# A change to a kernel

A Trainium2 kernel in raw Bass. Each change is traced through the code before it is run; then its result is given, and at the end why.

## The inputs

From the reference program:

~~~python
kernel_name = 'mk_vit_tower_postln_d2_tok_img1024_r4_68bce4'
~~~

The reference program's inputs, by name, type and shape:

~~~text
x: float32 [16, 3, 96, 96]
L0_tok_W: float32 [768, 256]
L0_tok_b: float32 [256]
L0_attn_Wq: float32 [256, 256]
L0_attn_Wk: float32 [256, 256]
L0_attn_Wv: float32 [256, 256]
L0_attn_Wo: float32 [256, 256]
L0_attn_bo: float32 [256]
L0_attn_rel_emb: float32 [32, 16]
L0_ffn_gate_w: bfloat16 [32, 256]
L0_ffn_bias: float32 [32]
L0_ffn_W1: bfloat16 [32, 256, 128]
L0_ffn_W3: bfloat16 [32, 256, 128]
L0_ffn_W2: bfloat16 [32, 128, 256]
L0_ffn_sw1: bfloat16 [128, 256]
L0_ffn_sw3: bfloat16 [128, 256]
L0_ffn_sw2: bfloat16 [256, 128]
L1_attn_w_qkv: float32 [768, 256]
L1_attn_w_out: float32 [256, 256]
L1_attn_b_out: float32 [256]
L1_ffn_phi_w: float32 [2048, 256]
L1_ffn_phi_b: float32 [2048]
L1_ffn_expert_w: float32 [64, 256, 256]
L1_ffn_expert_b: float32 [64, 256]
~~~

## The kernel

This version passes the check below. Parts that the changes do not touch are left out, as marked.

~~~python
from contextlib import ExitStack
import concourse.bass as bass
from concourse import mybir
ALU = mybir.AluOpType
ACT = mybir.ActivationFunctionType
AX = mybir.AxisListType
F32 = mybir.dt.float32
F16 = mybir.dt.float16
BF16 = mybir.dt.bfloat16
U32 = mybir.dt.uint32
P = 128
NIMG, SEQ = 16, 36
TOK = NIMG * SEQ
D = 256
KD = D // P
TILES = -(-TOK // P)
TPAD = TILES * P
LAST = TOK - (TILES - 1) * P
HEADS, DH = 16, 16
HH = HEADS // KD
GROUP = NIMG // 2
GT = GROUP * SEQ
SLOT = 64
PAIRS = NIMG // 2
PATCH_K = 768 // P
NEXP, TOPK, CAP = 32, 4, 256
CHUNKS = [(0, 256), (256, TOK - 256)]
SE, SP = 64, 32
NP_ = SE * SP
NPT = NP_ // P
HALF = NP_ // 2
EPS = 1e-5
SCALE = DH ** -0.5
MOE_W = 2 * KD * P + D
MOE_CHUNK = 3
PARTS = 4
MOE_LAG = 4
PHI_AT = (3, 6, 9, 12)
BIAS_AT = 10
UNITS = 2 * (NEXP + 1)
EW_SLOTS = 32
C_SCALE = 1024.0
W_SCALE = 256.0
SPLIT = ((0, 0), (0, 1), (1, 0))
EW_DMA = 2
BUCKETS = 32
CF = {}
CB = {}
# ... lines 49 to 53 left out
CF_W = _at
# ... lines 55 to 58 left out
CB_W = _at + _at % 2
class Chain:
    def __init__(self, eng, sem):
        self.eng, self.sem, self.n = eng, sem, 0
    def mark(self, ins):
        ins.then_inc(self.sem, 1)
        self.n += 1
        return self.n
    def need(self, n):
        self.eng.wait_ge(self.sem, n)
    def link(self, ins):
        self.need(self.mark(ins))
def build(nc, a, out):
    ctx = ExitStack()
    with ctx:
        def sb(name, shape, dt=F32):
            return ctx.enter_context(nc.sbuf_tensor("sb_" + name, shape, dt))
        def sem(name):
            return ctx.enter_context(nc.semaphore(name))
        bank = [ctx.enter_context(nc.psum_tensor(f"bank{i}", [P, 512], F32)) for i in range(8)]
# ... lines 79 to 95 left out
        stats = sb("stats", [P, 8, 6])
# ... lines 97 to 105 left out
        def carve(at, *shape):
            n = 1
            for s in shape:
                n *= s
            v = r1[:, at:at + n]
            assert at + n <= R1, (at, shape)
            if len(shape) > 1:
                names = "abcdef"[:len(shape)]
                v = v.rearrange("p (" + " ".join(names) + ") -> p " + " ".join(names),
                                **{x: s for x, s in zip(names[1:], shape[1:])})
            return v
        patches = carve(0, PATCH_K, TOK)
        tokw = carve(PATCH_K * TOK, PATCH_K, D)
        BD = carve(0, 4, GROUP, HH, SEQ)
        at = 4 * GROUP * HH * SEQ
# ... lines 121 to 129 left out
        PT = carve(at, 2, HEADS // 2, 2, SEQ); at += 2 * HEADS * SEQ
        sm0 = carve(at, 3, 3, HEADS); at += 9 * HEADS
        at = low
# ... lines 133 to 136 left out
        at = 0
# ... lines 138 to 152 left out
        at = 0
        L = carve(at, TILES, NP_); at += TILES * NP_
        Eb = carve(at, 3, HALF)
        Dp = carve(at + 3 * HALF, 3 * HALF).bitcast(F16).rearrange("p (b j n) -> p b j n", b=3, j=2)
        CT = carve(at, 2 * NPT * P).bitcast(F16).rearrange("p (b j n t) -> p b j n t", b=2, j=2, n=NPT)
        at += 2 * NPT * P
        ebr = [None, carve(at, NPT // 2, D)]; at += NPT // 2 * D
# ... lines 160 to 162 left out
        ebr[0] = carve(at, NPT // 2, D); at += NPT // 2 * D
        smD = carve(at, 2, 2, HALF // SP); at += 4 * HALF // SP
        smC = carve(at, TILES, 3, SP); at += 3 * TILES * SP
        Xs = Yt
        AW_SLOTS, PHI_SLOTS, BIAS_SLOTS = 6, NP_ // D, NP_ // (KD * D)
        LOW = EW_SLOTS - PHI_SLOTS - BIAS_SLOTS - BIAS_SLOTS // 2
        HALF_BIAS = EW_SLOTS - PHI_SLOTS - BIAS_SLOTS // 2
        def slot_floats(e0, e1):
            return ew[:, e0:e1].rearrange("p a b c -> p (a b c)")
# ... lines 172 to 176 left out
        FIRST = LOW + PHI_SLOTS + AW_SLOTS
        AGAIN = FIRST + EW_SLOTS - LOW
        def expert_at(e, n=1):
            if e < LOW:
                return ew[:, e:e + n]
            if e < LOW + PHI_SLOTS:
                return phi_slots[:, e - LOW:e - LOW + n]
            if e < FIRST:
                return aw[:, e - LOW - PHI_SLOTS:e - LOW - PHI_SLOTS + n]
            if e < AGAIN:
                return ew[:, e - FIRST + LOW:e - FIRST + LOW + n]
            return ew[:, e - AGAIN:e - AGAIN + n]
        gT_dram = nc.dram_tensor("gT_scratch", [NEXP, TOK], F32, kind="Internal").ap()
        S = {}
        def s(name):
            if name not in S:
                S[name] = sem(name)
            return S[name]
# ... lines 195 to 201 left out
        ld_eb = [sem(f"ld_eb{i}") for i in range(2)]
# ... lines 203 to 213 left out
        def tiles(t):
            return P if t < TILES - 1 else LAST
        def rows(b, t):
            return bank[b + t // 2][:, (t % 2) * D:(t % 2 + 1) * D]
        def piece(g, dh):
            return dh * 2 + g
        @block.sync
        def _(sp):
# ... lines 222 to 253 left out
            def load_experts(e0, e1):
                for e in range(e0, e1, EW_DMA):
                    i = e // EW_DMA
                    if i >= len(ld_ew):
                        sp.wait_ge(ld_ew[i % len(ld_ew)], 16)
                    sp.dma_start(expert_at(e, EW_DMA).rearrange("p n k h -> p (n k) h"),
                                 ewd[:, e:e + EW_DMA].rearrange("p n k h -> p (n k) h")).then_inc(ld_ew[i % len(ld_ew)], 16)
            def slot_bias(hf):
                for j in range(4):
                    sp.dma_start(ebr[hf][32 * j:32 * j + 32].rearrange("p n d -> p (n d)"),
                                 a["expert_b"][j, hf * NPT // 2 * D:(hf + 1) * NPT // 2 * D]
                                 .partition_broadcast(32)).then_inc(ld_eb[hf], 16)
            sp.dma_start(phib[0:96, :], a["phi_b"].partition_broadcast(96)).then_inc(s("ld_phib"), 16)
            load_experts(0, LOW)
# ... lines 268 to 276 left out
            for n in range(2, NPT):
                e = AGAIN + 4 * (n - 2)
                if e < SE:
                    sp.wait_ge(s("yt_mm"), n - 1)
                    load_experts(e, min(e + 4, SE))
            outs = 0
# ... lines 283 to 289 left out
        def _(pe):
            mm = nc.tensor.matmul
            def proj(b, w, g, dh, src=hT):
                for k in range(KD):
                    m = mm(bank[b][:, 0:GT], aw[:, w, k, dh * P:(dh + 1) * P], src[:, k, g * GT:(g + 1) * GT],
                           start=(k == 0), stop=(k == KD - 1))
                return m
            def values(w, b, signal, first=0):
                for j in range(2):
                    for k in range(KD):
                        m = mm(bank[first + b][:, j * D:(j + 1) * D],
                               xTi[:, k, 4 * b + 2 * j:4 * b + 2 * j + 2, :].rearrange("p i t -> p (i t)"),
                               aw[:, w, k, :], start=(k == 0), stop=(k == KD - 1), skip_group_check=True)
                m.then_inc(s(signal), 1)
            def out_proj(w, signal):
                for t in range(TILES):
                    for k in range(KD):
                        m = mm(rows(0, t), oT[:, k, t * P:(t + 1) * P], aw[:, w, k, :],
                               start=(k == 0), stop=(k == KD - 1), skip_group_check=True)
                    m.then_inc(s(signal), 1)
            def turn(base):
                for t in range(TILES):
                    pe.wait_ge(s("ln_ok"), base + t + 1)
                    for dh in range(KD):
                        to = bank[3 + dh][:, t * P:(t + 1) * P] if t < 4 else bank[5 + dh][:, 0:P]
                        m = nc.tensor.transpose(to, h[:, t, dh * P:(dh + 1) * P], ident)
                m.then_inc(s("lnT_mm"), 1)
# ... lines 317 to 371 left out
            def turn0(i):
                pe.wait_ge(s("p_ok"), i + 1)
                if i == 0:
                    pe.wait_ge(s("v_sb_a"), 4)
                    pe.wait_ge(s("v_sb_d"), 4)
                if i >= 1:
                    pe.wait_ge(s("pt_ok"), i)
                for hp in range(HEADS // 2):
                    m = nc.tensor.transpose(bank[4 + hp // 4][:, (hp % 4) * P:(hp % 4 + 1) * P],
                                            Pb[:, i % 2, hp].rearrange("p a b -> p (a b)"), ident)
                m.then_inc(s("tr_mm"), 1)
            def apply0(i):
                pe.wait_ge(s("pt_ok"), i + 1)
                if i >= 2:
                    pe.wait_ge(s("oT_ok"), i - 1)
                for im in range(2):
                    for hp in range(HEADS // 2):
                        m = mm(bank[6 + i % 2][32 * (hp % 4):32 * (hp % 4) + 32,
                                              (hp // 4) * 2 * SEQ + im * SEQ:(hp // 4) * 2 * SEQ + (im + 1) * SEQ],
                               Vbd[:, 2 * i + im, hp, :], PT[:, i % 2, hp, im, :],
                               start=True, stop=True, skip_group_check=True)
                m.then_inc(s("av_mm"), 1)
# ... lines 394 to 421 left out
            def queue_places():
                pe.wait_ge(s("mask_ok"), 1)
                for t in range(TILES):
                    for j in range(t + 1):
                        m = mm(bank[7][:, t * NEXP:(t + 1) * NEXP], cbv["before" if j == t else "ones"],
                               maskb[:, j, :], start=(j == 0), stop=(j == t), skip_group_check=True)
                m.then_inc(s("pos_mm"), 1)
            def turn_gates():
                pe.wait_ge(s("g_ok"), 1)
                for t in range(TILES):
                    b, o = (7, t * P) if t < 4 else (0, 0)
                    m = nc.tensor.transpose(bank[b][0:NEXP, o:o + P], rsc[:, 5, t, :], ident)
                m.then_inc(s("gT_mm"), 1)
            def up(u):
                e, ch = u // 2, u % 2
                t0, n = CHUNKS[ch]
                pe.wait_ge(ld_moe[e // MOE_CHUNK], 16)
                if u >= 2:
# ... lines 440 to 449 left out
            def down(u):
                e, ch = u // 2, u % 2
                t0, n = CHUNKS[ch]
                pe.wait_ge(s("parts_ok"), u + 1)
                if u == 0:
# ... lines 455 to 528 left out
            pe.wait_ge(s("phib_ok"), 1)
            def logits(u):
                hf, t = u // TILES, u % TILES
                for q in range(2):
                    n = 2 * u + q
                    if n >= 4:
                        pe.wait_ge(s("l_sb"), n - 3)
                    o = hf * HALF + q * 512
                    mm(bank[n % 4][:, :], cbv["ones"][0:96], phib3[0:96, o:o + 512], start=True, stop=False)
                    for k in range(KD):
                        for i, j in SPLIT:
                            m = mm(bank[n % 4][:, :], (xhi, xlo)[i][:, k, t * P:(t + 1) * P],
                                   phip[:, j, k, o:o + 512], start=False, stop=(k == KD - 1 and i == 1))
                    m.then_inc(s("l_mm"), 1)
            def gather(u):
                hf, t = u // TILES, u % TILES
                pe.wait_ge(s("dl_ok"), u + 1)
                if u == 0:
                    pe.wait_ge(s("hl_ok"), 1)
                if u == TILES:
                    pe.wait_ge(s("xt_sb"), 4)
                k = tiles(t)
                for n in range(8):
                    for i, j in SPLIT:
                        m = mm(bank[4 + n // 2][:, (n % 2) * D:(n % 2 + 1) * D],
                               Dp[0:k, u % 3, i, n * P:(n + 1) * P], hp[0:k, t, j, :],
                               start=(t == 0 and n % 2 == 0 and i + j == 0), stop=(t == TILES - 1 and i == 1),
                               skip_group_check=True)
                m.then_inc(s("xt_mm"), 1)
            def slots_in(n):
                pe.wait_ge(s("xtan"), n + 1)
                if n >= 2:
                    pe.wait_ge(s("xtT_sb"), n - 1)
                for k in range(KD):
                    m = nc.tensor.transpose(bank[n % 2][:, k * P:(k + 1) * P], Xs[:, n, k * P:(k + 1) * P], ident)
                m.then_inc(s("xtT_mm"), 1)
            def slots_out(n):
                pe.wait_ge(s("xtT_sb"), n + 1)
                if n >= 2:
                    pe.wait_ge(s("yt_sb"), n - 1)
                for e in range(4 * n, 4 * n + 4, EW_DMA):
                    i = e // EW_DMA
                    pe.wait_ge(ld_ew[i % len(ld_ew)], 16 * (i // len(ld_ew) + 1))
                for k in range(KD):
                    for j in range(4):
                        e = 4 * n + j
                        m = mm(bank[2 + n % 2][32 * j:32 * j + 32, 0:D], XTt[:, n % 2, k, 32 * j:32 * j + 32],
                               expert_at(e)[:, 0, k, :], start=(k == 0), stop=(k == KD - 1), skip_group_check=True)
                m.then_inc(s("yt_mm"), 1)
            def turn_weights(t):
                if t == 0:
                    pe.wait_ge(s("xt_sb"), 8)
                pe.wait_ge(s("nC"), t + 1)
                for b in range(4):
                    if t >= 1:
                        pe.wait_ge(s("ct_lo"), 4 * (t - 1) + b + 1)
                    for q in range(4):
                        n = 4 * b + q
                        m = nc.tensor.transpose(bank[4 + b][:, q * P:(q + 1) * P], L[:, t, n * P:(n + 1) * P], ident)
                    m.then_inc(s("ct_mm"), 1)
            def combine(t):
                pe.wait_ge(s("ct_sb"), 4 * (t + 1))
                pe.wait_ge(s("ct_lo"), 4 * (t + 1))
                if t == 0:
                    pe.wait_ge(s("yh_ok"), NPT)
                    pe.wait_ge(s("yl_ok"), NPT)
                    pe.wait_ge(s("yt_sb"), NPT)
                    pe.wait_ge(s("xtT_sb"), NPT)
                if t >= 2:
                    pe.wait_ge(s("y_sb"), t - 1)
                k = tiles(t)
                for n in range(NPT):
                    for i, j in SPLIT:
                        m = mm(bank[t % 2][0:k, 0:D], CT[:, t % 2, i, n, 0:k], Yp[:, n, j, :],
                               start=(n == 0 and i + j == 0), stop=(n == NPT - 1 and i == 1))
                m.then_inc(s("y_mm"), 1)
            def slots(n0, n1):
                for n in range(n0, n1 + 1):
                    if n < n1:
                        slots_in(n)
                    if n > n0:
                        slots_out(n - 1)
            for u in range(2 * TILES + 3):
                if u < 2 * TILES:
                    logits(u)
                if u >= 3:
                    gather(u - 3)
            pe.wait_ge(s("l_sb"), 4 * TILES)
            slots(0, NPT // 2)
            turn_weights(0)
            slots(NPT // 2, NPT)
            for t in range(1, TILES + 1):
                if t < TILES:
                    turn_weights(t)
                combine(t - 1)
        @block.scalar
        def _(act):
            A = nc.scalar.activation
            def scaled_copies(to, src):
                for hd in range(HH):
                    m = A(to[:, :, hd, :], src, ACT.Copy, scale=c["head"][:, hd:hd + 1])
                return m
            def values_evac(b, im, signal, first=0):
                v = bank[first + b][64 * im:64 * im + 64, :].rearrange("p (j h a d) -> p j h a d", j=2, a=2, d=DH)
                for par in range(2):
                    to = Vbd[64 * par:64 * par + 64, 4 * b:4 * b + 4].rearrange("p (j i) h d -> p j i h d", i=2)
                    m = A(to[:, :, im, :, DH * par:DH * par + DH], v[:, :, :, par, :], ACT.Copy)
                m.then_inc(s(signal), 1)
            def std(n, width):
                act.wait_ge(s("var_ok"), n)
                A(ln[:, 1, 0:width], ln[:, 0, 0:width], ACT.Sqrt).then_inc(s("std_ok"), 1)
# ... lines 640 to 659 left out
            def evac_pt(i):
                act.wait_ge(s("tr_mm"), i + 1)
                if i >= 2:
                    act.wait_ge(s("av_mm"), i - 1)
                for b in range(2):
                    m = A(PT[:, i % 2, 4 * b:4 * b + 4],
                          bank[4 + b][:, :].rearrange("p (h i q) -> p h i q", h=4, i=2)[:, :, :, 0:SEQ], ACT.Copy)
                m.then_inc(s("pt_ok"), 1)
# ... lines 668 to 681 left out
            def unit(u):
                return u % 2, CHUNKS[u % 2][1]
            def silu(u):
                act.wait_ge(s("ab_mm"), u + 1)
                if u >= 2:
                    act.wait_ge(s("p1_ok"), u - 1)
                A(act_s[:, u % 2, 0:unit(u)[1]], bank[3 + 2 * (u % 2)][:, 0:unit(u)[1]], ACT.Silu)\
                    .then_inc(s("silu_ok"), 1)
            def high(u):
                act.wait_ge(s("m_ok"), u + 1)
                if u >= PARTS:
                    act.wait_ge(s("w2_used"), u - PARTS + 1)
                n = unit(u)[1]
                A(parts[:, u % PARTS, 0, 0:n], act_m[:, u % 3, 0:n], ACT.Copy).then_inc(s("hi_ok"), 1)
            def middle(u):
                act.wait_ge(s("rest_ok"), u + 1)
                n = unit(u)[1]
                A(parts[:, u % PARTS, 1, 0:n], act_r[:, u % 2, 0:n], ACT.Copy).then_inc(s("mid_ok"), 1)
# ... lines 700 to 714 left out
            def plain1(u):
                src = Qs[:, 1, u, :].rearrange("p (i t) -> p i t", i=GROUP)
                scaled_copies(BD[:, 2 * u + 1], src).then_inc(s("q1a_ok"), 1)
# ... lines 718 to 753 left out
            A(hp[:, :, 0, :], h[:, :, :], ACT.Copy).then_inc(s("hh_ok"), 1)
            def exp_c(t):
                act.wait_ge(s("sC"), t + 1)
                A(L[:, t, :], L[:, t, :], ACT.Exp).then_inc(s("eC"), 1)
            def slots_tanh(n):
                if n % 8 == 0:
                    act.wait_ge(s("xln"), n // 8 + 1)
                i = n % 8
                A(Xs[:, n, :], Xs[:, n, :], ACT.Tanh, bias=ln[:, 4, i:i + 1], scale=ln[:, 2, i:i + 1])\
                    .then_inc(s("xtan"), 1)
            def slots_turned(n):
                act.wait_ge(s("xtT_mm"), n + 1)
                if n >= 2:
                    act.wait_ge(s("yt_mm"), n - 1)
                A(XTt[:, n % 2].rearrange("p a b -> p (a b)"), bank[n % 2][:, 0:D], ACT.Copy).then_inc(s("xtT_sb"), 1)
            def slots_high(n):
                act.wait_ge(s("yt_sb"), n + 1)
                A(Yp[:, n, 0, :], ebr[n // (NPT // 2)][:, n % (NPT // 2), :], ACT.Copy).then_inc(s("yh_ok"), 1)
            def slots(hf):
                n0 = hf * NPT // 2
                for n in range(n0 - 2, n0 + NPT // 2 + 2):
                    if n0 <= n < n0 + NPT // 2:
                        slots_turned(n)
                    if n + 2 < n0 + NPT // 2:
                        slots_tanh(n + 2)
                    if n - 2 >= n0:
                        slots_high(n - 2)
            def slots_std(hf):
                act.wait_ge(s("xvar"), hf + 1)
                A(ln[:, 1, 0:8], ln[:, 0, 0:8], ACT.Sqrt).then_inc(s("xstd"), 1)
            def weights_turned(t):
                for b in range(4):
                    act.wait_ge(s("ct_mm"), 4 * t + b + 1)
                    if t >= 2 and b == 0:
                        act.wait_ge(s("y_mm"), t - 1)
                    A(CT[:, t % 2, 0, 4 * b:4 * b + 4].rearrange("p a b -> p (a b)"), bank[4 + b][:, :],
                      ACT.Copy, scale=C_SCALE).then_inc(s("ct_sb"), 1)
            def logits_out(u):
                hf, t = u // TILES, u % TILES
                for q in range(2):
                    o = hf * HALF + q * 512
                    act.wait_ge(s("l_mm"), 2 * u + q + 1)
                    A(L[:, t, o:o + 512], bank[(2 * u + q) % 4][:, :], ACT.Copy, scale=1.0 / W_SCALE)\
                        .then_inc(s("l_sb"), 1)
            def exp_d(u):
                act.wait_ge(s("sD"), u + 1)
                A(Eb[:, u % 3, :], Eb[:, u % 3, :], ACT.Exp).then_inc(s("eD"), 1)
            def high_d(u):
                act.wait_ge(s("nD"), u + 1)
                if u >= 3:
                    act.wait_ge(s("xt_mm"), u - 2)
                A(Dp[:, u % 3, 0, :], Eb[:, u % 3, :], ACT.Copy, scale=C_SCALE).then_inc(s("dh_ok"), 1)
            for u in range(2 * TILES + 2):
                if u < 2 * TILES:
                    logits_out(u)
                if 1 <= u <= 2 * TILES:
                    exp_d(u - 1)
                if u >= 2:
                    high_d(u - 2)
            slots_std(0)
            slots(0)
            exp_c(0)
            exp_c(1)
            weights_turned(0)
            slots_std(1)
            slots(1)
            for t in range(1, TILES):
                if t + 1 < TILES:
                    exp_c(t + 1)
                weights_turned(t)
            std(4, TILES)
        @block.vector
        def _(dve):
            V = nc.vector
            ch = Chain(dve, s("dve_chain"))
            link = ch.link
            def layernorm(n0, signal, counts, k_last):
                added = []
                for b in range(3):
                    dve.wait_ge(s(signal), counts[b])
                    w, k = (2, P) if b < 2 else (1, k_last)
                    added.append(ch.mark(V.tensor_tensor(
                        h[0:k, 2 * b:2 * b + w, :], bank[b][0:k, 0:w * D].rearrange("p (t d) -> p t d", t=w),
                        h[0:k, 2 * b:2 * b + w, :], ALU.add)))
                    if b:
                        statistics(2 * b - 2, 2, added[b - 1])
                statistics(TILES - 1, 1, added[2])
                for t in range(TILES):
                    m = V.bn_aggr(mv[:, t, :], stats[:, t, :])
                link(m)
                rstd(n0, TILES, "var_ok", "std_ok")
                for t in range(TILES):
                    V.tensor_scalar(h[:, t, :], h[:, t, :], mv[:, t, 0:1], ln[:, 2, t:t + 1], ALU.subtract,
                                    ALU.mult).then_inc(s("ln_ok"), 1)
            def turned(n):
                dve.wait_ge(s("lnT_mm"), n)
                V.tensor_copy(hT[:, 1, 0:4 * P], bank[4][:, :])
                V.tensor_copy(hT[:, 1, 4 * P:TPAD], bank[6][:, 0:P]).then_inc(s("lnT_sb"), 1)
            def low_rows(n):
                dve.wait_ge(s("lnT_mm"), n)
                for dh in range(KD):
                    dve.wait_ge(s("xhi_ok"), (n - 1) + dh + 1)
                    V.tensor_tensor(xlo[:, dh, 0:4 * P], bank[3 + dh][:, :], xhi[:, dh, 0:4 * P], ALU.subtract)
                    V.tensor_tensor(xlo[:, dh, 4 * P:TPAD], bank[5 + dh][:, 0:P], xhi[:, dh, 4 * P:TPAD],
                                    ALU.subtract).then_inc(s("lnT_sb"), 1)
            def statistics(t0, n, after):
                ch.need(after)
                for t in range(t0, t0 + n):
                    m = V.bn_stats(stats[:, t, :], h[:, t, :])
                ch.link(m)
            def rstd(n, w, sv, ss):
                V.tensor_scalar(ln[:, 0, 0:w], mv[:, 0:w, 1], EPS, None, ALU.add).then_inc(s(sv), 1)
                newton(n, w, ss, sv, n)
            def newton(n, w, ss, sv, nv):
                dve.wait_ge(s(sv), nv)
                dve.wait_ge(s(ss), n)
                link(V.reciprocal(ln[:, 2, 0:w], ln[:, 1, 0:w]))
                link(V.tensor_tensor(ln[:, 3, 0:w], ln[:, 2, 0:w], ln[:, 2, 0:w], ALU.mult))
                link(V.tensor_tensor(ln[:, 3, 0:w], ln[:, 3, 0:w], ln[:, 0, 0:w], ALU.mult))
                link(V.tensor_scalar(ln[:, 3, 0:w], ln[:, 3, 0:w], -0.5, 1.5, ALU.mult, ALU.add))
                link(V.tensor_tensor(ln[:, 2, 0:w], ln[:, 2, 0:w], ln[:, 3, 0:w], ALU.mult))
            def values_evac(b, im, signal, first=0):
                v = bank[first + b][64 * im:64 * im + 64, :].rearrange("p (j h a d) -> p j h a d", j=2, a=2, d=DH)
                for par in range(2):
                    to = Vbd[64 * par:64 * par + 64, 4 * b:4 * b + 4].rearrange("p (j i) h d -> p j i h d", i=2)
                    m = V.tensor_copy(to[:, :, im, :, DH * par:DH * par + DH], v[:, :, :, par, :])
                m.then_inc(s(signal), 1)
            def expand(to, src):
                return V.tensor_tensor(to, src.unsqueeze(2).broadcast_to([P, GROUP, HH, SEQ]),
                                       c["head"].unsqueeze(1).unsqueeze(3).broadcast_to([P, GROUP, HH, SEQ]),
                                       ALU.mult)
# ... lines 885 to 894 left out
            for hf in range(2):
                k0 = hf * (SEQ // 2)
                m = V.tensor_tensor(
                    bias0[:, :, k0:k0 + SEQ // 2],
                    bank[6 + hf][:, 0:SEQ // 2 * HEADS].rearrange("p (k h) -> p h k", h=HEADS),
                    c["cmask"][:, k0:k0 + SEQ // 2].unsqueeze(1).broadcast_to([P, HEADS, SEQ // 2]), ALU.add)
            m.then_inc(s("bias_ok"), 1)
            for i in range(3):
                dve.wait_ge(s("h_tr"), i + 1)
                w = 2 if i < 2 else 1
                V.tensor_tensor(h[:, 2 * i:2 * i + w, :],
                                bank[4 + i % 2][:, 0:w * D].rearrange("p (t d) -> p t d", t=w),
                                attn_b[:, :].unsqueeze(1).broadcast_to([P, w, D]), ALU.add).then_inc(s("h_res"), 1)
            dve.wait_ge(s("hT_mm"), 4)
            for g in range(2):
# ... lines 910 to 912 left out
            def add0(i):
                dve.wait_ge(s("sc_mm"), i + 1)
                if i >= 3:
                    dve.wait_ge(s("p_ok"), i - 2)
                for dh in range(KD):
                    m = V.tensor_tensor(S0[:, i % 3, 8 * dh:8 * dh + 8, :],
                                        bank[2 * (i % 2) + dh][:, 0:288].rearrange("p (h k) -> p h k", h=8),
                                        bias0[:, 8 * dh:8 * dh + 8, :], ALU.add)
                m.then_inc(s("sc_free"), 1)
                dve.wait_ge(s("sc_free"), i + 1)
                V.tensor_reduce(sm0[:, i % 3, 0, :], S0[:, i % 3], AX.X, ALU.max).then_inc(s("mx_ok"), 1)
            def sum0(i):
                dve.wait_ge(s("exp_ok"), i + 1)
                link(V.tensor_reduce(sm0[:, i % 3, 1, :], S0[:, i % 3], AX.X, ALU.add))
                V.reciprocal(sm0[:, i % 3, 2, :], sm0[:, i % 3, 1, :]).then_inc(s("rs_ok"), 1)
            def out0(i):
                dve.wait_ge(s("av_mm"), i + 1)
                V.tensor_copy(oT[:, :, 2 * i * SEQ:2 * (i + 1) * SEQ],
                              bank[6 + i % 2][:, 0:4 * SEQ].rearrange("p (a b) -> p a b", a=KD)).then_inc(s("oT_ok"), 1)
# ... lines 932 to 946 left out
            link(V.tensor_tensor(rsc[:, 2], rsc[:, 1], route_b[:, :].unsqueeze(1).broadcast_to([P, TILES, NEXP]),
                                 ALU.add))
            for t in range(TILES):
                m = V.max(rmax[:, t, :], rsc[:, 2, t, :])
# ... lines 951 to 954 left out
            link(V.tensor_tensor(req, c["iota"].unsqueeze(1).unsqueeze(3).broadcast_to([P, TILES, NEXP, TOPK]),
                                 ridx[:, :, 0:TOPK].bitcast(U32).unsqueeze(2).broadcast_to([P, TILES, NEXP, TOPK]),
                                 ALU.is_equal))
            link(V.tensor_reduce(rsc[:, 3], req, AX.X, ALU.add))
            V.tensor_copy(maskb, rsc[:, 3]).then_inc(s("mask_ok"), 1)
            link(V.tensor_tensor(rsc[:, 4], rsc[:, 1], rsc[:, 3], ALU.mult))
            link(V.tensor_reduce(rsum[:, 0, :], rsc[:, 4], AX.X, ALU.add))
            link(V.tensor_scalar(rsum[:, 0, :], rsum[:, 0, :], 1e-12, None, ALU.max))
            link(V.reciprocal(rsum[:, 1, :], rsum[:, 0, :]))
            link(V.tensor_tensor(rsc[:, 4], rsc[:, 4], rsum[:, 1, :].unsqueeze(2).broadcast_to([P, TILES, NEXP]),
                                 ALU.mult))
# ... lines 966 to 969 left out
            def product(u):
                n = CHUNKS[u % 2][1]
                dve.wait_ge(s("silu_ok"), u + 1)
                if u >= 2:
                    dve.wait_ge(s("m_ok"), u - 1)
                V.tensor_tensor(act_p[:, u % 2, 0:n], bank[4 + 2 * (u % 2)][:, 0:n], act_s[:, u % 2, 0:n],
                                ALU.mult).then_inc(s("p1_ok"), 1)
            def rest(u):
                n = CHUNKS[u % 2][1]
                dve.wait_ge(s("hi_ok"), u + 1)
                V.tensor_tensor(act_r[:, u % 2, 0:n], act_m[:, u % 3, 0:n], parts[:, u % PARTS, 0, 0:n],
                                ALU.subtract).then_inc(s("rest_ok"), 1)
            def low_part(u):
                n = CHUNKS[u % 2][1]
                dve.wait_ge(s("mid_ok"), u + 1)
                V.tensor_tensor(parts[:, u % PARTS, 2, 0:n], act_r[:, u % 2, 0:n], parts[:, u % PARTS, 1, 0:n],
                                ALU.subtract).then_inc(s("parts_ok"), 1)
# ... lines 987 to 996 left out
            def by_image(v):
                return v.rearrange("p (i t) -> p i t", i=GROUP)
            for n in range(8):
                g, dh = n % 2, (n // 2) % 2
# ... lines 1001 to 1010 left out
                link(V.tensor_tensor(swapped, swapped, c["sin"].unsqueeze(1).broadcast_to([P, GROUP, SEQ]), ALU.mult))
                V.tensor_tensor(to, turned_x, swapped, ALU.add).then_inc(s("rope_ok"), 1)
            dve.wait_ge(s("zero_ok"), 6)
            for j in range(4):
                dve.wait_ge(s("v1_mm"), j + 1)
                values_evac(j, 1, "v1_d")
            def plain1(u):
                dve.wait_ge(s("s1_mm"), 4 * (u - 1))
                expand(BD[:, 2 * (u % 2) + 1], Qs[:, 1, u, :].rearrange("p (i t) -> p i t", i=GROUP))\
                    .then_inc(s("q1d_ok"), 1)
            def out1(st):
                u, j = st // 4, st % 4
                g, dh = u // 2, u % 2
                dve.wait_ge(s("av1_mm"), st + 1)
                link(V.reciprocal(dn1[:, st % 2, :], bank[5 + 2 * (st % 2)][:, 0:2 * SEQ]))
                o = (g * GROUP + 2 * j) * SEQ
                V.tensor_tensor(oT[:, dh, o:o + 2 * SEQ], bank[4 + 2 * (st % 2)][:, 0:2 * SEQ], dn1[:, st % 2, :],
                                ALU.mult).then_inc(s("o1_ok"), 1)
# ... lines 1029 to 1050 left out
            for t in range(TILES):
                m = V.tensor_tensor(h[:, t, :], h[:, t, :], attn_b[:, :], ALU.add)
            link(m)
            layernorm(3, "wo1_mm", (2, 4, 5), P)
            low_rows(3)
            def max_c(t, hf):
                V.tensor_reduce(smC[:, t, 2 * hf, :],
                                L[:, t, hf * HALF:(hf + 1) * HALF].rearrange("p (n s) -> p s n", s=SP), AX.X,
                                ALU.max).then_inc(s("pC"), 1)
                if hf:
                    dve.wait_ge(s("pC"), TILES + t + 1)
                    V.tensor_tensor(smC[:, t, 0, :], smC[:, t, 0, :], smC[:, t, 2, :], ALU.max).then_inc(s("mC"), 1)
            def sum_c(t):
                dve.wait_ge(s("eC"), t + 1)
                link(V.tensor_reduce(smC[:, t, 1, :], L[:, t, :].rearrange("p (n s) -> p s n", s=SP), AX.X,
                                     ALU.add))
                link(V.reciprocal(smC[:, t, 1, :], smC[:, t, 1, :]))
                V.tensor_tensor(L[:, t, :].rearrange("p (n s) -> p n s", s=SP),
                                L[:, t, :].rearrange("p (n s) -> p n s", s=SP),
                                smC[:, t, 1, :].unsqueeze(1).broadcast_to([P, SE, SP]),
                                ALU.mult).then_inc(s("nC"), 1)
            def max_d(u):
                hf, t = u // TILES, u % TILES
                dve.wait_ge(s("l_sb"), 2 * u + 2)
                V.tensor_reduce(smD[:, u % 2, 0, :],
                                L[:, t, hf * HALF:(hf + 1) * HALF].rearrange("p (n s) -> p n s", s=SP), AX.X,
                                ALU.max).then_inc(s("mD"), 1)
            def sum_d(u):
                dve.wait_ge(s("eD"), u + 1)
                if u >= 2:
                    dve.wait_ge(s("nD"), u - 1)
                link(V.tensor_reduce(smD[:, u % 2, 1, :], Eb[:, u % 3].rearrange("p (n s) -> p n s", s=SP), AX.X,
                                     ALU.add))
                V.reciprocal(smD[:, u % 2, 1, :], smD[:, u % 2, 1, :]).then_inc(s("rD"), 1)
            def low_d(u):
                dve.wait_ge(s("dh_ok"), u + 1)
                V.scalar_tensor_tensor(Dp[:, u % 3, 1, :], Eb[:, u % 3, :], C_SCALE, Dp[:, u % 3, 0, :], ALU.mult,
                                       ALU.subtract).then_inc(s("dl_ok"), 1)
            def slots_stats(hf):
                dve.wait_ge(s("xt_mm"), TILES * (hf + 1))
                for b in range(4):
                    V.tensor_scalar(Xs[:, 8 * hf + 2 * b:8 * hf + 2 * b + 2, :],
                                    bank[4 + b][:, :].rearrange("p (n d) -> p n d", n=2), -33000.0 * C_SCALE, 65000.0 * C_SCALE,
                                    ALU.max, ALU.min).then_inc(s("xt_sb"), 1)
                dve.wait_ge(s("xt_sb"), 4 * (hf + 1))
            def slots_variance():
                for n in range(8):
                    m = V.bn_stats(stats[:, n, :], Xs[:, slots_at[0] + n, :])
                link(m)
                for n in range(8):
                    m = V.bn_aggr(mv[:, n, :], stats[:, n, :])
                link(m)
                slots_at[0] += 8
                V.tensor_scalar(ln[:, 0, 0:8], mv[:, 0:8, 1], EPS * C_SCALE ** 2, None, ALU.add)\
                    .then_inc(s("xvar"), 1)
            slots_at = [0]
            def slots_norm(hf):
                newton(hf + 1, 8, "xstd", "xvar", hf + 1)
                V.scalar_tensor_tensor(ln[:, 4, 0:8], mv[:, 0:8, 0], -1.0, ln[:, 2, 0:8], ALU.mult, ALU.mult)\
                    .then_inc(s("xln"), 1)
            def slots_out(hf):
                for n in range(hf * NPT // 2, (hf + 1) * NPT // 2):
                    dve.wait_ge(s("yt_mm"), n + 1)
                    if n % (NPT // 2) == 0:
                        dve.wait_ge(ld_eb[hf], 64)
                    b = ebr[hf][:, n % (NPT // 2), :]
                    V.tensor_tensor(b, bank[2 + n % 2][:, 0:D], b, ALU.add)\
                        .then_inc(s("yt_sb"), 1)
            for u in range(2 * TILES + 2):
                if u < 2 * TILES:
                    max_d(u)
                if 1 <= u <= 2 * TILES:
                    sum_d(u - 1)
                if u == TILES + 3:
                    slots_stats(0)
                if u >= 2:
                    low_d(u - 2)
                if u < 2 * TILES:
                    max_c(u % TILES, u // TILES)
                if u == 2 * TILES - 1:
                    slots_variance()
            slots_norm(0)
            def weights_low(t):
                for b in range(4):
                    dve.wait_ge(s("ct_sb"), 4 * t + b + 1)
                    n = slice(4 * b, 4 * b + 4)
                    V.scalar_tensor_tensor(CT[:, t % 2, 1, n].rearrange("p a b -> p (a b)"), bank[4 + b][:, :],
                                           C_SCALE, CT[:, t % 2, 0, n].rearrange("p a b -> p (a b)"), ALU.mult,
                                           ALU.subtract).then_inc(s("ct_lo"), 1)
            slots_out(0)
            sum_c(0)
            slots_stats(1)
            slots_variance()
            slots_norm(1)
            weights_low(0)
            sum_c(1)
            slots_out(1)
            sum_c(2)
            for t in range(TILES):
                k = tiles(t)
                if t + 1 < TILES:
                    weights_low(t + 1)
                if t + 3 < TILES:
                    sum_c(t + 3)
                dve.wait_ge(s("y_mm"), t + 1)
                V.scalar_tensor_tensor(h[0:k, t, :], bank[t % 2][0:k, 0:D], 1.0 / C_SCALE, h[0:k, t, :], ALU.mult,
                                       ALU.add).then_inc(s("y_sb"), 1)
                dve.wait_ge(s("y_sb"), t + 1)
                link(V.bn_stats(stats[:, t, :], h[:, t, :]))
                link(V.bn_aggr(mv[:, t, :], stats[:, t, :]))
            rstd(4, TILES, "var_ok", "std_ok")
            for t in range(TILES):
                V.tensor_scalar(h[:, t, :], h[:, t, :], mv[:, t, 0:1], ln[:, 2, t:t + 1], ALU.subtract,
                                ALU.mult).then_inc(s("fin_ok"), 1)
        @block.gpsimd
        def _(pool):
            G = nc.gpsimd
            pool.wait_ge(s("hT_mm"), 4)
            G.memset(pads[:, 0, :, :, SEQ:SLOT], 0.0).then_inc(s("zero_ok"), 1)
# ... lines 1170 to 1177 left out
            def bcast(v):
                return v.unsqueeze(2).broadcast_to([P, HEADS, SEQ])
            def norm0(i):
                pool.wait_ge(s("rs_ok"), i + 1)
                if i >= 2:
                    pool.wait_ge(s("tr_mm"), i - 1)
                G.tensor_tensor(Pb[:, i % 2].rearrange("p a b c -> p (a b) c")[:, :, 0:SEQ], S0[:, i % 3],
                                bcast(sm0[:, i % 3, 2, :]), ALU.mult).then_inc(s("p_ok"), 1)
# ... lines 1186 to 1211 left out
            def rotated1(u):
                if u >= 2:
                    pool.wait_ge(s("s1_mm"), 4 * (u - 1))
                pool.wait_ge(s("rope_ok"), (1, 3, 2, 4)[u])
                src = Qs[:, 0, u, :].rearrange("p (i t) -> p i t", i=GROUP)
                G.tensor_tensor(BD[:, 2 * (u % 2)], src.unsqueeze(2).broadcast_to([P, GROUP, HH, SEQ]),
                                c["head"].unsqueeze(1).unsqueeze(3).broadcast_to([P, GROUP, HH, SEQ]),
                                ALU.mult).then_inc(s("q1p_ok"), 1)
# ... lines 1220 to 1228 left out
            def by_expert(v):
                return v.rearrange("p (n s) -> p n s", s=SP)
            def sub_d(u):
                hf, t = u // TILES, u % TILES
                pool.wait_ge(s("mD"), u + 1)
                if u >= 3:
                    pool.wait_ge(s("dl_ok"), u - 2)
                G.tensor_tensor(by_expert(Eb[:, u % 3]), by_expert(L[:, t, hf * HALF:(hf + 1) * HALF]),
                                smD[:, u % 2, 0, :].unsqueeze(2).broadcast_to([P, HALF // SP, SP]),
                                ALU.subtract).then_inc(s("sD"), 1)
            def norm_d(u):
                pool.wait_ge(s("rD"), u + 1)
                G.tensor_tensor(by_expert(Eb[:, u % 3]), by_expert(Eb[:, u % 3]),
                                smD[:, u % 2, 1, :].unsqueeze(2).broadcast_to([P, HALF // SP, SP]),
                                ALU.mult).then_inc(s("nD"), 1)
            def sub_c(t):
                pool.wait_ge(s("mC"), t + 1)
                pool.wait_ge(s("sD"), TILES + t + 1)
                G.tensor_tensor(by_expert(L[:, t, :]), by_expert(L[:, t, :]),
                                smC[:, t, 0, :].unsqueeze(1).broadcast_to([P, SE, SP]),
                                ALU.subtract).then_inc(s("sC"), 1)
            pool.wait_ge(s("hh_ok"), 1)
# ... lines 1251 to 1258 left out
            def slots_low(n):
                pool.wait_ge(s("yh_ok"), n + 1)
                G.tensor_tensor(Yp[:, n, 1, :], ebr[n // (NPT // 2)][:, n % (NPT // 2), :], Yp[:, n, 0, :],
                                ALU.subtract).then_inc(s("yl_ok"), 1)
            for t in range(1, TILES):
                sub_c(t)
            for n in range(NPT):
                slots_low(n)
def vit_tower(nc, *args):
    build(nc, dict(zip(NAMES, args[:-1])), args[-1])
NAMES = ["patches", "tok_w", "tok_b", "wq0", "wk0", "wv0", "wo0", "bo0", "rel_emb", "gate_w", "route_b", "moe_w",
         "wq1", "wk1", "wv1", "wo1", "bo1", "phi_w", "phi_b", "expert_w", "expert_b", "cf", "cb"]
def constants(np):
    cf = np.zeros((P, CF_W), np.float32)
    cb = np.zeros((P, CB_W), np.float32)
    def f(n):
        return cf[:, CF[n][0]:CF[n][0] + CF[n][1]]
    def b(n):
        return cb[:, CB[n][0]:CB[n][0] + CB[n][1]]
    p = np.arange(P)
    f("ident")[:] = np.eye(P)
# ... lines 1280 to 1297 left out
    for part in range(3):
        for i in range(BUCKETS):
            b("bucket")[part * BUCKETS + i] = (bucket == i)
    return cf, cb
def kernel(**inputs):
    import numpy as _np
# ... lines 1304 to 1309 left out
    def expert(w1, w3, w2):
        n = w1.shape[0]
        up = [w.reshape(n, KD, P, P).transpose(0, 2, 1, 3).reshape(n, P, KD * P) for w in (w1, w3)]
        return _np.concatenate(up + [w2], axis=2)
    qkv = i["L1_attn_w_qkv"].T
    q1, k1, v1 = qkv[:, 0:D], qkv[:, D:2 * D], qkv[:, 2 * D:3 * D]
    cf, cb = constants(_np)
    host = {
# ... lines 1318 to 1328 left out
        "expert_w": i["L1_ffn_expert_w"],
        "expert_b": i["L1_ffn_expert_b"].reshape(NPT, 4, D).transpose(1, 0, 2).reshape(4, NPT * D),
        "cf": cf, "cb": cb.astype(i["L0_ffn_gate_w"].dtype),
    }
    nc = _bacc.Bacc("TRN2", target_bir_lowering=False, num_devices=1)
    arrays, args = {}, []
    for name in NAMES:
        v = _np.ascontiguousarray(host[name])
        arrays[f"in_{name}_dram"] = v
        args.append(nc.dram_tensor(f"in_{name}_dram", v.shape, _mybir.dt.from_np(v.dtype), kind="ExternalInput").ap())
    out = nc.dram_tensor("out_0_dram", (TOK, D), _mybir.dt.float32, kind="ExternalOutput").ap()
    vit_tower(nc, *args, out)
    r = _run(nc, [arrays], core_ids=[0])
    return r.results[0]["out_0_dram"].reshape(NIMG, SEQ, D)
~~~

## The check

Each version is built for the chip and then run in the instruction-level simulator with its race detector on. The run must end, and the outputs must be finite and agree with the reference within bounds. A version can fail by a data race, a semaphore race, a deadlock, NaN or inf, wrong values, a read of memory that it has not written, or a refusal by the build. The simulator fills memory that was never written with NaN and refuses most reads of bytes that still belong to an earlier tile.

## Change 1, to the kernel above

~~~diff
--- before.py
+++ after.py
@@ -609,8 +609,10 @@
                     if n > n0:
                         slots_out(n - 1)
             for u in range(2 * TILES + 3):
-                if u < 2 * TILES:
+                if u < 2 * TILES - 1:
                     logits(u)
+                if u == 2 * TILES - 2:
+                    logits(u + 1)
                 if u >= 3:
                     gather(u - 3)
             pe.wait_ge(s("l_sb"), 4 * TILES)
@@ -769,7 +771,7 @@
             def slots_high(n):
                 act.wait_ge(s("yt_sb"), n + 1)
                 A(Yp[:, n, 0, :], ebr[n // (NPT // 2)][:, n % (NPT // 2), :], ACT.Copy).then_inc(s("yh_ok"), 1)
-            def slots(hf):
+            def slots(hf, beside):
                 n0 = hf * NPT // 2
                 for n in range(n0 - 2, n0 + NPT // 2 + 2):
                     if n0 <= n < n0 + NPT // 2:
@@ -778,6 +780,8 @@
                         slots_tanh(n + 2)
                     if n - 2 >= n0:
                         slots_high(n - 2)
+                    if n in beside:
+                        beside[n]()
             def slots_std(hf):
                 act.wait_ge(s("xvar"), hf + 1)
                 A(ln[:, 1, 0:8], ln[:, 0, 0:8], ACT.Sqrt).then_inc(s("xstd"), 1)
@@ -808,18 +812,16 @@
                     logits_out(u)
                 if 1 <= u <= 2 * TILES:
                     exp_d(u - 1)
+                if u == 2 * TILES:
+                    slots_std(0)
                 if u >= 2:
                     high_d(u - 2)
-            slots_std(0)
-            slots(0)
-            exp_c(0)
-            exp_c(1)
+            slots(0, {0: lambda: exp_c(0), 5: lambda: slots_std(1)})
+            slots(1, {9: lambda: exp_c(1), 13: lambda: exp_c(2)})
             weights_turned(0)
-            slots_std(1)
-            slots(1)
             for t in range(1, TILES):
-                if t + 1 < TILES:
-                    exp_c(t + 1)
+                if t + 2 < TILES:
+                    exp_c(t + 2)
                 weights_turned(t)
             std(4, TILES)
         @block.vector
@@ -1064,7 +1066,9 @@
                 dve.wait_ge(s("eC"), t + 1)
                 link(V.tensor_reduce(smC[:, t, 1, :], L[:, t, :].rearrange("p (n s) -> p s n", s=SP), AX.X,
                                      ALU.add))
-                link(V.reciprocal(smC[:, t, 1, :], smC[:, t, 1, :]))
+                return ch.mark(V.reciprocal(smC[:, t, 1, :], smC[:, t, 1, :]))
+            def norm_c(t, summed):
+                ch.need(summed)
                 V.tensor_tensor(L[:, t, :].rearrange("p (n s) -> p n s", s=SP),
                                 L[:, t, :].rearrange("p (n s) -> p n s", s=SP),
                                 smC[:, t, 1, :].unsqueeze(1).broadcast_to([P, SE, SP]),
@@ -1086,49 +1090,48 @@
                 dve.wait_ge(s("dh_ok"), u + 1)
                 V.scalar_tensor_tensor(Dp[:, u % 3, 1, :], Eb[:, u % 3, :], C_SCALE, Dp[:, u % 3, 0, :], ALU.mult,
                                        ALU.subtract).then_inc(s("dl_ok"), 1)
-            def slots_stats(hf):
+            def slots_clip(hf):
                 dve.wait_ge(s("xt_mm"), TILES * (hf + 1))
                 for b in range(4):
                     V.tensor_scalar(Xs[:, 8 * hf + 2 * b:8 * hf + 2 * b + 2, :],
                                     bank[4 + b][:, :].rearrange("p (n d) -> p n d", n=2), -33000.0 * C_SCALE, 65000.0 * C_SCALE,
                                     ALU.max, ALU.min).then_inc(s("xt_sb"), 1)
-                dve.wait_ge(s("xt_sb"), 4 * (hf + 1))
-            def slots_variance():
-                for n in range(8):
-                    m = V.bn_stats(stats[:, n, :], Xs[:, slots_at[0] + n, :])
-                link(m)
+            def slots_stats(n0, n1):
+                dve.wait_ge(s("xt_sb"), 4 * (n0 // 8 + 1))
+                for n in range(n0, n1):
+                    m = V.bn_stats(stats[:, n % 8, :], Xs[:, n, :])
+                return ch.mark(m)
+            def slots_variance(hf, last):
+                ch.need(last)
                 for n in range(8):
                     m = V.bn_aggr(mv[:, n, :], stats[:, n, :])
                 link(m)
-                slots_at[0] += 8
                 V.tensor_scalar(ln[:, 0, 0:8], mv[:, 0:8, 1], EPS * C_SCALE ** 2, None, ALU.add)\
                     .then_inc(s("xvar"), 1)
-            slots_at = [0]
             def slots_norm(hf):
                 newton(hf + 1, 8, "xstd", "xvar", hf + 1)
                 V.scalar_tensor_tensor(ln[:, 4, 0:8], mv[:, 0:8, 0], -1.0, ln[:, 2, 0:8], ALU.mult, ALU.mult)\
                     .then_inc(s("xln"), 1)
-            def slots_out(hf):
-                for n in range(hf * NPT // 2, (hf + 1) * NPT // 2):
-                    dve.wait_ge(s("yt_mm"), n + 1)
-                    if n % (NPT // 2) == 0:
-                        dve.wait_ge(ld_eb[hf], 64)
-                    b = ebr[hf][:, n % (NPT // 2), :]
-                    V.tensor_tensor(b, bank[2 + n % 2][:, 0:D], b, ALU.add)\
-                        .then_inc(s("yt_sb"), 1)
+            def slot_out(n):
+                hf = n // (NPT // 2)
+                dve.wait_ge(s("yt_mm"), n + 1)
+                if n % (NPT // 2) == 0:
+                    dve.wait_ge(ld_eb[hf], 64)
+                b = ebr[hf][:, n % (NPT // 2), :]
+                V.tensor_tensor(b, bank[2 + n % 2][:, 0:D], b, ALU.add).then_inc(s("yt_sb"), 1)
             for u in range(2 * TILES + 2):
                 if u < 2 * TILES:
                     max_d(u)
                 if 1 <= u <= 2 * TILES:
                     sum_d(u - 1)
                 if u == TILES + 3:
-                    slots_stats(0)
+                    slots_clip(0)
                 if u >= 2:
                     low_d(u - 2)
                 if u < 2 * TILES:
                     max_c(u % TILES, u // TILES)
                 if u == 2 * TILES - 1:
-                    slots_variance()
+                    slots_variance(0, slots_stats(0, 8))
             slots_norm(0)
             def weights_low(t):
                 for b in range(4):
@@ -1137,21 +1140,30 @@
                     V.scalar_tensor_tensor(CT[:, t % 2, 1, n].rearrange("p a b -> p (a b)"), bank[4 + b][:, :],
                                            C_SCALE, CT[:, t % 2, 0, n].rearrange("p a b -> p (a b)"), ALU.mult,
                                            ALU.subtract).then_inc(s("ct_lo"), 1)
-            slots_out(0)
-            sum_c(0)
-            slots_stats(1)
-            slots_variance()
-            slots_norm(1)
+            slots_clip(1)
+            for n in range(NPT // 2):
+                slot_out(n)
+                if n < 4:
+                    last = slots_stats(8 + 2 * n, 10 + 2 * n)
+                if n == 4:
+                    slots_variance(1, last)
+                if n == 6:
+                    slots_norm(1)
+            for n in range(NPT // 2, NPT):
+                slot_out(n)
+                t, at = (n - NPT // 2) // 4, n % 4
+                if at == 0:
+                    summed = sum_c(t)
+                if at == 2:
+                    norm_c(t, summed)
             weights_low(0)
-            sum_c(1)
-            slots_out(1)
-            sum_c(2)
+            norm_c(2, sum_c(2))
             for t in range(TILES):
                 k = tiles(t)
                 if t + 1 < TILES:
                     weights_low(t + 1)
                 if t + 3 < TILES:
-                    sum_c(t + 3)
+                    norm_c(t + 3, sum_c(t + 3))
                 dve.wait_ge(s("y_mm"), t + 1)
                 V.scalar_tensor_tensor(h[0:k, t, :], bank[t % 2][0:k, 0:D], 1.0 / C_SCALE, h[0:k, t, :], ALU.mult,
                                        ALU.add).then_inc(s("y_sb"), 1)
~~~

### Trace

1. The hunks, in order.
- PE main loop: `logits(9)` moves from u=9 to u=8, ahead of `gather(5)` (banks 0-3, `l_mm`, `l_sb`).
- ACT `slots(hf, beside)`: gains callbacks run at the end of chosen trips.
- ACT main sequence: `slots_std(0)` moves to u=10, before `high_d(8)`; `exp_c(0)` and `slots_std(1)` go inside `slots(0)`; `exp_c(1)` and `exp_c(2)` go inside `slots(1)`; `weights_turned(0)` now follows `slots(1)` (`sC`, `eC`, `xvar`, `xstd`, `ct_sb`).
- DVE `sum_c`: split into `sum_c`, which returns a mark, and `norm_c` (`smC`, `L`, `nC`).
- DVE slots functions: `slots_stats` becomes `slots_clip`, plus a ranged `slots_stats`, plus `slots_variance(hf, last)`; `slots_out` becomes `slot_out(n)` (`Xs`, `stats`, `mv`, `ln`, `xt_sb`, `xvar`, `yt_sb`).
- DVE sequence: the clip of half 1 goes ahead of `slot_out(0)`, its statistics and norm go among `slot_out(0..7)`; `sum_c`/`norm_c` of tiles 0 and 1 go among `slot_out(8..15)`; `weights_low(0)` follows.

2. Constants: TOK=576, TILES=5, NPT=16, HALF=1024. The PE loop runs u=0..12. At u=8 it issues `logits(8)`, `logits(9)`, `gather(5)`. At u=9 only `gather(6)` remains. Ten `logits` calls are still made, each once and in order. `logits(9)` has n=18 and 19, so it waits for `l_sb` 15 and 16, which `logits_out(7)` gives on ACT at u=7. Ahead of that on ACT is `high_d(4)`, needing `xt_mm` 2 from `gather(1)`, issued by PE at u=4. No loop arises here.

3. Does `gather(5)` still get its clearance? It waits `xt_sb` 4, from `slots_clip(0)` at DVE u=8. That clip waits `xt_mm` 5, which `gather(4)` gives at PE u=7. Before it, `max_d(8)` needs `l_sb` 18 from `logits(8)`, already issued. Banks 4-7 are read by the clip before `gather(5)` starts them again.

4. ACT u=10 runs `exp_d(9)`, then `slots_std(0)`, which waits `xvar` 1. DVE gives that at the end of u=9, after `low_d(7)`, which needs `dh_ok` 8 from `high_d(7)` at ACT u=9. `high_d(8)` is not needed for it, so the move is harmless. `ln[:, 1, 0:8]` is read by `newton` only after `xstd` 1.

5. Statistics of half 1. For n=0..3, `slots_stats(8 + 2 * n, 10 + 2 * n)` covers Xs 8..15 and writes `stats` 0..7. Its wait is `4 * (n0 // 8 + 1)` = 8, met by `slots_clip(1)`'s four increments on top of four. The last mark is returned at n=3 and `ch.need(last)` is met at n=4; the chain has only DVE increments. The final marked `bn_stats` follows the others on a FIFO engine.

6. Can `slots_norm(1)` overwrite `ln[:, 2]` and `ln[:, 4]` while ACT still reads them for tanh(0..7)? It follows `slot_out(6)`, which waits `yt_mm` 7. PE issues `slots_in(7)`, with `pe.wait_ge(s("xtan"), n + 1)` = 8, ahead of `slots_out(6)`. All eight tanhs have therefore completed. Closed by that `xtan` wait.

7. Can `slots_std(1)` inside ACT `slots(0)` block? It runs after trip n=5, when turned(5), tanh(7) and high(3) have been issued. It needs `xvar` 2, given after DVE `slot_out(4)`, which needs `yt_mm` 5. PE `slots_out(4)` needs `xtT_sb` 5 (turned(4), ACT n=4), `xtan` 6 through `slots_in(5)` (tanh(5), ACT n=3) and `yt_sb` 3. All come earlier. `exp_c(0)` at n=0 waits `sC` 1 from `sub_c(0)` in pool lines left out; its input `mC` 1 comes from DVE u=5.

8. `slots_clip(1)` now precedes `slot_out(0)`. It waits `xt_mm` 10, and `gather(9)` needs `dl_ok` 10 from `low_d(9)`, already issued by DVE. Xs tiles 8..15 are a part of `Yt`, whose carve is left out; any overlap with `Yp` cannot be judged from the printed lines.

9. The normalised weights: who waits on `nC`? PE's tail after the main loop is untouched by the diff: `slots(0, NPT // 2)`, then `turn_weights(0)`, then `slots(NPT // 2, NPT)`. In `turn_weights(0)` stand `pe.wait_ge(s("xt_sb"), 8)` and `pe.wait_ge(s("nC"), t + 1)`, i.e. `nC` ≥ 1. So PE passes to slot tiles 8..15 only once one `nC` increment has arrived.

10. Where does `nC` 1 come from now? The only printed increment ends `norm_c`. DVE's first call is in `for n in range(NPT // 2, NPT)`: n=8 runs `slot_out(8)`, then at=0 gives `sum_c(0)`; n=9 runs `slot_out(9)`; n=10 runs `slot_out(10)`, then at=2 gives `norm_c(0, summed)`. Before the change, `sum_c(0)`, with its `nC` increment, ran between `slots_out(0)` and `slots_out(1)`.

11. What does `slot_out(8)` wait for? `dve.wait_ge(s("yt_mm"), n + 1)` is 9. PE's `slots(0, 8)` issues `slots_out(0..7)`: at trip n=8 it skips `slots_in(8)` because `n < n1` is false, then calls `slots_out(7)`. `yt_mm` therefore stops at 8. The ninth increment is in `slots_out(8)`, after `slots_in(8)`, both in the second `slots` call and behind `turn_weights(0)`.

12. Could another engine break this? ACT enters `slots(1, ...)`: tanh(8) and tanh(9) can run after `xln` 2, then `slots_turned(8)` waits `xtT_mm` 9, which PE owes. The pool's `slots_low(8)` waits `yh_ok` 9, which ACT owes. SP's expert loads wait on `yt_mm` and increment neither `nC` nor `yt_mm`. The cycle is PE waiting for `nC` 1, DVE waiting for `yt_mm` 9, with ACT waiting behind PE.

13. The later parts, briefly. `weights_turned(0)` after `slots(1)` on ACT and `weights_low(0)` after `slot_out(15)` on DVE would suit a PE order with `turn_weights(0)` after all slots. With the printed PE order they are never reached. `norm_c(2, sum_c(2))` onward has consistent counts: `eC` 3 comes from `exp_c(2)` at ACT trip 13.

14. Weighing. Steps 2 to 7 show ordered accesses up to `slot_out(7)`; the unseen `Yt`/`Yp` overlap is only a possibility. The cycle of steps 9 to 12 needs no particular timing: every schedule stops with `nC` at 0 and `yt_mm` at 8. The forecast is a deadlock between PE's `turn_weights(0)` and DVE's `slot_out(8)`.

Verdict before the run: it deadlocks (chance of passing: 2 in 100).

### Result

The version deadlocked.

~~~text
DeadlockException: Deadlock detected!
simulate(): machine quiescent with 45 timeline(s) still parked — deadlock:
  core 0 I-227: parked on SemWait { wait: SyncWait { sync_type: semaphore, id: 252, ant_name: Some("fin_ok"), wait_mode: sem_ge_imm, wait_value: Some(1), wait_reg: None }, receive_overhead_ns: 0 }
  core 0 I-2949: parked on SemWait { wait: SyncWait { sync_type: semaphore, id: 229, ant_name: Some("nC"), wait_mode: sem_ge_imm, wait_value: Some(1), wait_reg: None }, receive_overhead_ns: 29 }
~~~

## Trying a fix

Steps 9 to 12 found this fault: the parked wait for `nC` at least 1 is PE's in `turn_weights(0)`. `norm_c(0, summed)` stands behind `slot_out(10)`, so PE must issue its second `slots` call first. The `fin_ok` wait for 1 is downstream.

~~~diff
--- before.py
+++ after.py
@@ -618,6 +618,6 @@
             pe.wait_ge(s("l_sb"), 4 * TILES)
             slots(0, NPT // 2)
+            slots(NPT // 2, NPT)
             turn_weights(0)
-            slots(NPT // 2, NPT)
             for t in range(1, TILES + 1):
                 if t < TILES:
~~~

PE now gives `yt_mm` 9 to 16 without `nC`, DVE reaches `norm_c(0, summed)`, and ACT and DVE take up the turned weights after their slots. The two `slots` calls stay apart: merged, `slots_in(8)` would need `xtan` 9 ahead of `slots_out(7)`, while ACT's `slots_high(7)` stands before `tanh(8)`. The tail counts `ct_sb`, `ct_lo`, `nC` and `eC` agree. What remains is the left-out carves and the left-out place of `sub_c(0)`, a small risk. Chance of passing: 90 in 100.

The patched version passed the check.

The run confirms that the cycle is gone, in the simulator only, not on a chip. The patch cures the fault, but "PE must issue its second `slots` call first" is too strong: `norm_c(0, summed)` needs `yt_mm` 11, which `slots_out(10)` gives. So `turn_weights(0)` could also stand on PE after `slots_out(10)`. Another place is DVE, with `sum_c(0)` and `norm_c(0, summed)` ahead of `slot_out(8)`. The place on DVE was not run.

## Why change 1 failed

In the original kernel the same PE lines were safe because DVE ran `sum_c(0)`, increment included, straight after `slots_out(0)`.

The deciding rule comes from the code: each queue runs in program order, and in the printed lines only `norm_c` increments `nC` and only PE's `slots_out` increments `yt_mm`. A chip would hang too, since the Trainium skill's page on debugging hangs lists an unsatisfiable set of semaphore waits as a cause; not run there.

The trace in hindsight. The forecast was right, by the true cause. Steps 9 to 12 decided it, with DVE's parked wait inferred from the code, since the message prints only `nC` and `fin_ok`. Step 7 left `sub_c(0)` to pool lines left out, and step 8 left the `Yt`/`Yp` carve open. The patched version keeps both as they were, so the check raises no fault there; a simulator pass settles neither for a chip.

To carry over. When a producer's work is spread among the trips of a loop, take each wait of the consumer queue and count whether the trips ahead of its increment can finish with only what that queue has issued before the wait; here `nC` 1 needed `yt_mm` 11 while PE had issued 8.
